# A change to a kernel

A Trainium2 kernel in raw Bass. Each change is traced through the code before it is run; then its result is given, and at the end why.

## The inputs

From the reference program:

~~~python
kernel_name = 'mk_recurrent_d1_jaxref_r8_aba9d5'
~~~

The reference program's inputs, by name, type and shape:

~~~text
L0_attn_x: float32 [4, 512, 128]
L0_attn_Wq: float32 [128, 128]
L0_attn_bq: float32 [128]
L0_attn_Wl: float32 [128, 32]
L0_attn_bl: float32 [32]
L0_attn_Wk: float32 [32, 128]
L0_attn_bk: float32 [128]
L0_attn_Wv: float32 [32, 128]
L0_attn_bv: float32 [128]
L0_attn_Wo: float32 [128, 128]
L0_attn_bo: float32 [128]
L0_ffn_Wqkv: float32 [6, 128, 3072]
L0_ffn_q_scale: float32 [6, 64]
L0_ffn_k_scale: float32 [6, 64]
L0_ffn_Wo: float32 [6, 1024, 128]
L0_ffn_ln_g: float32 [6, 128]
L0_ffn_ln_b: float32 [6, 128]
L0_ffn_W1: float32 [6, 128, 682]
L0_ffn_b1: float32 [6, 682]
L0_ffn_W2: float32 [6, 341, 128]
L0_ffn_b2: float32 [6, 128]
~~~

## The kernel

This version passes the check below. Parts that the changes do not touch are left out, as marked.

~~~python
import concourse.bass as bass
from concourse import mybir
from contextlib import ExitStack
import numpy as np
B, S, D = 4, 512, 128
T = B * S
NT = T // 128
H = 16
DH = D // H
LAT = D // 4
DEPTH = 6
HD = 64
INNER = H * HD
PAIRS = INNER // 128
W = 32
NW = S // W
HID = int(D * 4 * 2 / 3)
HT = HID // 128
TAIL = HID - HT * 128
HN = HT + 1
NU = B * HN
NPAR = 5 + 2 * HN
NEG = -1e30
def gated_stack_kernel(nc, x, wq0, wl0, wk0, wv0, vec0, wog0, qkv, wo, par, w1, w2,
                       rot, mask, const, out):
    f32, bf16 = mybir.dt.float32, mybir.dt.bfloat16
    ALU, ACT, AX = mybir.AluOpType, mybir.ActivationFunctionType, mybir.AxisListType
    ds = bass.ds
    ctx = ExitStack()
    with ctx:
        def sb(name, shape, dt=f32):
            return ctx.enter_context(nc.sbuf_tensor(name, shape, dt))
        def sem(name):
            return ctx.enter_context(nc.semaphore(name))
        xT = sb("xT", [128, T])
        xs = sb("xs", [128, B, S])
        rot_sb = sb("rot_sb", [128, 4, S])
        mask_sb = sb("mask_sb", [128, 1024], bf16)
        const_sb = sb("const_sb", [128, 608])
# ... lines 40 to 47 left out
        wo_sb = sb("wo_sb", [128, 128])
        par_all = sb("par_all", [128, DEPTH * NPAR])
        par_sb = sb("par_sb", [128, NPAR])
        w1_sb = sb("w1_sb", [128, 2 * HID])
        w2_sb = sb("w2_sb", [128, HN, 128])
        big = sb("big", [128, 18 * T])
        def region(n, k=1):
            return big[:, n * T:(n + k) * T]
        qE, kE, uq, uk, xsw, qr, kr, sqq, sqk, P0, P1, oT = (region(n) for n in range(12))
        V = [region(12).rearrange("p (w c) -> p w c", c=128), region(13).rearrange("p (w c) -> p w c", c=128)]
        xsw = xsw.rearrange("p (w c) -> p w c", c=128)
        P = (P0, P1)
        Pv = [t.rearrange("p (h w c) -> p h w c", h=2, c=64) for t in P]
        PD = region(14, 4).rearrange("p (h w s b l) -> p h w s b l", h=2, s=2, b=B, l=W)
        rq_row = sb("rq_row", [128, 2, NW + 1, W])
# ... lines 63 to 66 left out
        SKEW = NW + 2
# ... lines 68 to 85 left out
        PT = [region(n, 2).rearrange("p (c k t) -> p c k t", c=4, k=2) for n in (8, 10, 12)]
# ... lines 87 to 108 left out
        s_dram = nc.dram_tensor("scored_out", [128, T], f32, kind="Internal").ap()
        scratch = nc.dram_tensor("piece_scratch", [2, 3, 128, 512], bf16, kind="Internal").ap()
        X = ctx.enter_context(nc.psum_tensor("X", [128, 2048], f32))
        Y = ctx.enter_context(nc.psum_tensor("Y", [128, 2048], f32))
        def pairs(t, h):
            a = t[:, h]
            return bass.AP(a.tensor, a.offset, [list(a.ap[0]), [W, NW], [1, 2 * W]])
        def bank(t, n, k=1):
            return t[:, 512 * n:512 * (n + k)]
        ld_x, ld_c, ld_w0 = [sem(f"ld_x{q}") for q in range(4)], sem("ld_c"), sem("ld_w0")
        init_v, init_p = sem("init_v"), sem("init_p")
        i_var, i_rstd, i_xn, i_tr, i_xT = (sem(n) for n in ("i_var", "i_rstd", "i_xn", "i_tr", "i_xT"))
        dv = sem("dv")
        a_q, a_lat, a_latA, a_k, a_vmm, a_pc, a_v, a_qf, a_kf = (
            sem(n) for n in ("a_q", "a_lat", "a_latA", "a_k", "a_vmm", "a_pc", "a_v", "a_qf", "a_kf"))
        a_scr, a_st, a_s, a_mx, a_mp, a_mt, a_mr, a_mrow = (
            sem(n) for n in ("a_scr", "a_st", "a_s", "a_mx", "a_mp", "a_mt", "a_mr", "a_mrow"))
        a_rT = sem("a_rT")
        a_sT, a_exp, a_pv, a_raw, a_den, a_rec, a_on, a_acc, a_out = (
            sem(n) for n in ("a_sT", "a_exp", "a_pv", "a_raw", "a_den", "a_rec", "a_on", "a_acc", "a_out"))
        ld_qkv, ld_wo, ld_rot, rot_ok = sem("ld_qkv"), sem("ld_wo"), sem("ld_rot"), sem("rot_ok")
        s_saved, ld_end, pd_zero, pd_ok, sq_ok, xs_zero = (sem(n) for n in ("s_saved", "ld_end", "pd_zero", "pd_ok", "sq_ok", "xs_zero"))
        xs_ok, xsw_ok, par_ok = sem("xs_ok"), sem("xsw_ok"), sem("par_ok")
        p_mm, p_ev = sem("p_mm"), sem("p_ev")
        v_mm, v_ev = sem("v_mm"), sem("v_ev")
        ss_mm, ss_tr, rn_ok, rq_ok, m_ok = (sem(n) for n in ("ss_mm", "ss_tr", "rn_ok", "rq_ok", "m_ok"))
        u_ok, c_ok, sh_ok, r_ok = (sem(n) for n in ("u_ok", "c_ok", "sh_ok", "r_ok"))
        s_mm, s_rd, s_sub, e_ok, d_ok, pn_ok = (sem(n) for n in ("s_mm", "s_rd", "s_sub", "e_ok", "d_ok", "pn_ok"))
        o_mm, o_ev, y_mm, y_add = (sem(n) for n in ("o_mm", "o_ev", "y_mm", "y_add"))
        ld_w = sem("ld_w")
        c_mm, c_ev, var_mm, var_ev, rs_ok, rb_mm, t_ok, xn_ok = (
            sem(n) for n in ("c_mm", "c_ev", "var_mm", "var_ev", "rs_ok", "rb_mm", "t_ok", "xn_ok"))
        h_mm, g_ok, h_ok, z_mm, z_add = (sem(n) for n in ("h_mm", "g_ok", "h_ok", "z_mm", "z_add"))
        f_g, f_p, f_tr, f_o, st = (sem(n) for n in ("f_g", "f_p", "f_tr", "f_o", "st"))
        rs, vr = sem("rs"), sem("vr")
        sm, lo, po = sem("sm"), sem("lo"), sem("po")
        passed = sem("passed")
        block = ctx.enter_context(nc.Block())
        BESIDE = 20
        AHEAD = 32 - BESIDE
        top_slots = (bank(X, 0, 2), bank(X, 2, 2), bank(Y, 0, 2))
        def stand(eng):
            eng.sem_inc(passed, 1)
        @block.sync
        def _(sp):
            xv = x.rearrange("(n p) d -> p n d", p=128)
            for q in range(4):
                sp.dma_start(x_in[:, 4 * q:4 * q + 4, :], xv[:, 4 * q:4 * q + 4, :]).then_inc(ld_x[q], 16)
            sp.dma_start(const_sb[:], const).then_inc(ld_c, 16)
            for dst, src in ((wq0_sb, wq0), (wl0_sb, wl0), (wk0_sb, wk0), (wv0_sb, wv0), (vec0_sb, vec0)):
                sp.dma_start(dst[:], src).then_inc(ld_w0, 16)
            sp.dma_start(wog_sb[:], wog0.rearrange("p (g m) -> p g m", g=4)).then_inc(ld_w0, 16)
            sp.dma_start(mask_f, mask).then_inc(ld_c, 16)
            sp.dma_start(par_all[:], par).then_inc(ld_c, 16)
            sp.dma_start(slab[:], qkv[0]).then_inc(ld_qkv, 16)
            sp.dma_start(wo_sb[:], wo[0]).then_inc(ld_wo, 16)
            sp.dma_start(w1_sb[:], w1[0]).then_inc(ld_w, 16)
            sp.dma_start(w2_sb[:, 0:HT, :], w2[0, 0:HT * 128].rearrange("(j p) n -> p j n", p=128)).then_inc(ld_w, 16)
            sp.dma_start(w2_sb[0:TAIL, HT, :], w2[0, HT * 128:HID]).then_inc(ld_w, 16)
            sp.wait_ge(init_p, 9)
            def stacks(b, par):
                for t in range(2):
                    sp.wait_ge(a_pc, 2 * b + 1 + t)
                    sp.dma_start(scratch[t].rearrange("c p t -> p c t"), pieces[:, t]).then_inc(a_scr, 16)
                sp.wait_ge(a_scr, 32 * b + 32)
                stand(sp)
                sp.wait_ge(a_sT, 32 * b + 32)
                for c in range(3):
                    for p in range(3):
                        sp.dma_start(qst[par][24 * p + 8 * c:24 * p + 8 * c + 8, :, :],
                                     scratch[0, p].rearrange("(r h) t -> r h t", h=H)).then_inc(a_st, 16)
                for c in range(3):
                    sp.dma_start(kst[par][24 * c:24 * c + 24, :, :],
                                 scratch[1].rearrange("c (r h) t -> (c r) h t", h=H)).then_inc(a_st, 16)
                sp.wait_ge(a_mr, b + 1)
                for p in range(3):
                    sp.dma_start(qst[par][96 + p:97 + p, :, :], mrows[16 * p:16 * p + 16, :]).then_inc(a_mrow, 16)
            with sp.Fori(0, B // 2) as j:
                for k in range(2):
                    stacks(2 * j + k, k)
            sp.dma_start(rot_sb[:], rot.rearrange("p (a t) -> p a t", a=4)).then_inc(ld_rot, 16)
            sp.wait_ge(a_out, B + 1)
            sp.dma_start(s_dram, s_new).then_inc(s_saved, 16)
            def next_qkv(it):
                sp.wait_ge(v_mm, 4 * it + 4)
                stand(sp)
                sp.dma_start(slab[:], qkv[it + 1]).then_inc(ld_qkv, 16)
            def next_wo(it):
                sp.wait_ge(y_mm, 4 * it + 4)
                stand(sp)
                sp.dma_start(wo_sb[:], wo[it + 1]).then_inc(ld_wo, 16)
            with sp.Fori(0, DEPTH - 1) as L:
                next_qkv(L * PAIRS)
                next_qkv(L * PAIRS + 1)
                with sp.Fori(0, PAIRS - 2) as hp:
                    next_qkv(L * PAIRS + hp + 2)
                    next_wo(L * PAIRS + hp)
                sp.wait_ge(r_ok, 2 * PAIRS * L + 2 * PAIRS)
                stand(sp)
                sp.dma_start(rot_sb[:], rot.rearrange("p (a t) -> p a t", a=4)).then_inc(ld_rot, 16)
                next_wo(L * PAIRS + PAIRS - 2)
                next_wo(L * PAIRS + PAIRS - 1)
                sp.wait_ge(z_mm, 4 * L + 4)
                stand(sp)
                sp.dma_start(w1_sb[:], w1[L + 1]).then_inc(ld_w, 16)
                sp.dma_start(w2_sb[:, 0:HT, :],
                             w2[L + 1, 0:HT * 128].rearrange("(j p) n -> p j n", p=128)).then_inc(ld_w, 16)
                sp.dma_start(w2_sb[0:TAIL, HT, :], w2[L + 1, HT * 128:HID]).then_inc(ld_w, 16)
            next_qkv((DEPTH - 1) * PAIRS)
            next_qkv((DEPTH - 1) * PAIRS + 1)
            with sp.Fori(0, PAIRS - 3) as hp:
                next_qkv((DEPTH - 1) * PAIRS + hp + 2)
                next_wo((DEPTH - 1) * PAIRS + hp)
            next_wo((DEPTH - 1) * PAIRS + PAIRS - 3)
            next_wo((DEPTH - 1) * PAIRS + PAIRS - 2)
            sp.wait_ge(y_mm, 4 * DEPTH * PAIRS)
            sp.wait_ge(s_saved, 16)
            sp.dma_start(sT, s_dram).then_inc(ld_end, 16)
# ... lines 227 to 233 left out
        def _(pe):
            def mm(o, l, r, start=True, stop=True, **k):
                return pe.matmul(o, l, r, start=start, stop=stop, **k)
            pe.wait_ge(ld_c, 48)
            pe.wait_ge(init_v, 7)
            for n in range(NT):
                pe.wait_ge(i_xn, n + 1)
                pe.transpose(Y[:, n * 128:n * 128 + 128], x_n[:, n, :], ident).then_inc(i_tr, 1)
            pe.wait_ge(ld_w0, 96)
            pe.wait_ge(i_xT, 4)
            pe.sem_inc(a_sT, 64)
            pe.sem_inc(s_mm, 2)
            pe.sem_inc(o_mm, 1)
            def l0_qk(b):
                xb = xT[:, ds(b * S, S)]
                mm(bank(Y, 0), wq0_sb[:], xb).then_inc(a_q, 1)
                mm(bank(Y, 1)[0:LAT], wl0_sb[:], xb).then_inc(a_lat, 1)
                pe.wait_ge(a_latA, b + 1)
                pe.wait_ge(a_qf, b + 1)
                mm(bank(Y, 0), wk0_sb[:], latA[0:LAT, :]).then_inc(a_k, 1)
            def l0_v(b):
                for k in range(4):
                    i = mm(bank(Y, 2)[:, 128 * k:128 * k + 128], latA[0:LAT + 1, 128 * k:128 * k + 128], wv0_sb[:])
                i.then_inc(a_vmm, 1)
            def l0_top(b, par, n):
                h, q = n // 4, n % 4
                if n == 0:
                    pe.wait_ge(a_kf, b + 1)
                    pe.wait_ge(a_st, 192 * b + 192)
                if n >= 2:
                    pe.wait_ge(a_mx, 64 * b + n - 1)
                mm(bank(Y, n % 2), qst[par][0:72, h, 128 * q:128 * q + 128], kst[par][0:72, h, :]).then_inc(a_s, 1)
            def l0_top2(b, par, m, first):
                if m == 0:
                    pe.wait_ge(a_kf, b + 1)
                    pe.wait_ge(a_st, 192 * b + 192)
                if m >= 3:
                    pe.wait_ge(a_mx, 64 * b + 2 * m - 4)
                for n in (2 * m, 2 * m + 1):
                    h, q = n // 4, n % 4
                    mm(top_slots[(m - first) % 3][:, 512 * (n % 2):512 * (n % 2) + 512],
                       qst[par][0:72, h, 128 * q:128 * q + 128], kst[par][0:72, h, :]).then_inc(a_s, 1)
            def l0_rows(b):
                pe.wait_ge(a_mp, b + 1)
                stand(pe)
                for q in range(4):
                    i = pe.transpose(bank(Y, 0).bitcast(bf16)[0:48, 128 * q:128 * q + 128],
                                     mpc[:, q].rearrange("p c h -> p (c h)"), identb[:])
                i.then_inc(a_mt, 1)
                pe.wait_ge(a_mr, b + 1)
# ... lines 284 to 297 left out
            def l0_unit(b, par, lot, c):
                if lot == 0 and c == 0:
                    pe.wait_ge(a_mrow, 48 * b + 48)
                h, n = 4 * (lot // 2) + c, 4 * lot + c
                if n >= 2:
                    pe.wait_ge(a_exp, 32 * b + n - 1)
                for k in range(2):
                    t = 2 * (lot % 2) + k
                    i = mm(bank(X, 2 * (n % 2) + k), kst[par][0:99, h, 128 * t:128 * t + 128], qst[par][0:99, h, :])
                i.then_inc(a_sT, 1)
                if c % 2 and lot:
                    l0_pv(b, lot - 1, c // 2)
            def l0_out(b, g):
                pe.wait_ge(a_on, 4 * b + g + 1)
                if g == 0:
                    pe.wait_ge(a_out, b + 1)
                i = mm(bank(Y, 3), wog_sb[:, g, :], onorm[:, g, :], start=g == 0, stop=g == 3)
                if g == 3:
                    i.then_inc(a_acc, 1)
# ... lines 317 to 346 left out
            YB = (1, 2, 3, 0)
            def project(it, t, ns=range(4)):
                if t == 0:
                    pe.wait_ge(ld_qkv, 16 * it + 16)
                for n in ns:
                    b = YB[n]
                    if t == 0:
                        pe.wait_ge(y_add, 4 * it + n + 1)
                    else:
                        pe.wait_ge(p_ev, 8 * it + n + 1)
                    mm(bank(Y, b), slab[:, t, :], xs[:, b, :]).then_inc(p_mm, 1)
            def project_v(it):
                for w in range(NW):
                    if w % 4 == 0:
                        pe.wait_ge(p_ev, 8 * it + 5 + (3, 0, 1, 2)[w // 4])
                    i = mm(Y[:, 128 * w:128 * w + 128], xsw[:, w, :], slab[:, 2, :])
                    if w % 4 == 3:
                        i.then_inc(v_mm, 1)
            def norms(it):
                pe.wait_ge(v_ev, 4 * it + 1)
                pe.wait_ge(sq_ok, 2 * it + 2)
                for t in range(2):
                    for b in range(B):
                        i = mm(bank(Y, 0)[32 * b:32 * b + 32], headsum[:, t, :], (sqq, sqk)[t][:, S * b:S * b + S],
                               start=t == 0, stop=t == 1)
                i.then_inc(ss_mm, 1)
            BESIDE_S = {(0, 7): (0, 3)}
            def scores(it, beside=False):
                pe.wait_ge(o_ev, 4 * it + 4)
                for n in range(4):
                    mm(bank(X, n), identb[:], mask_sb[:, 512 * (n % 2):512 * (n % 2) + 512])
                pe.wait_ge(r_ok, 2 * it + 2)
                stand(pe)
                for h in range(2):
                    for w in range(NW):
# ... lines 382 to 406 left out
            def out_project(it, next_in_banks):
                pe.wait_ge(ld_wo, 16 * it + 16)
                for n, b in enumerate(YB):
                    pe.wait_ge(o_ev, 4 * it + n + 9)
                    pe.wait_ge(y_add, 4 * it + n + 9)
                    if next_in_banks:
                        pe.wait_ge(v_ev, 4 * it + 9 + b)
                        if b == 0:
                            pe.wait_ge(ss_tr, it + 3)
                    mm(bank(Y, b), wo_sb[:], oT[:, S * n:S * n + S]).then_inc(y_mm, 1)
# ... lines 417 to 423 left out
                def start(it):
                    pe.wait_ge(ss_tr, it + 1)
                    pe.wait_ge(v_ev, 4 * it + 4)
                def step(it, par):
                    pe.wait_ge(s_rd, 2 * it)
                    start(it)
                    project(it + 1, 0, range(3))
                    scores(it, True)
                    project(it + 1, 1, range(0, 4))
                    outputs(it - 1, 1 - par, it)
                    project_v(it + 1)
                    norms(it + 1)
                    out_project(it - 1, True)
# ... lines 437 to 467 left out
                def down(b):
                    if b >= 2:
                        pe.wait_ge(z_add, 4 * L + b + 3)
                    for j in range(HN):
                        pe.wait_ge(h_ok, NU * L + HN * b + j + 1)
                        k = 128 if j < HT else TAIL
                        i = mm(bank(Y, 2 + b % 2), w2_sb[0:k, j, :], hid[0:k, b % 2, j, :], start=j == 0, stop=j == HT)
                    i.then_inc(z_mm, 1)
# ... lines 476 to 494 left out
        def _(act):
            def copy(o, i):
                return act.activation(o, i, ACT.Copy)
# ... lines 498 to 504 left out
            def l0_latent(b):
                act.wait_ge(a_lat, b + 1)
                act.activation(latA[0:LAT, :], bank(Y, 1)[0:LAT], ACT.Identity,
                               bias=vec0_sb[0:LAT, 3:4]).then_inc(a_latA, 1)
            def l0_exps(b):
                for lot in range(8):
                    if lot >= 3:
                        act.wait_ge(a_pv, 8 * b + lot - 2)
                    for c in range(4):
                        n = 4 * lot + c
                        act.wait_ge(a_sT, 32 * b + n + 65)
                        act.activation(PT[lot % 3][:, c], bank(X, 2 * (n % 2), 2).rearrange("p (k t) -> p k t", k=2),
                                       ACT.Exp).then_inc(a_exp, 1)
                act.wait_ge(a_acc, b + 1)
                act.activation(s_new[:, ds(b * S, S)], bank(Y, 3), ACT.Identity, bias=vec0_sb[:, 2:3]).then_inc(a_out, 1)
            l0_latent(0)
            with act.Fori(0, B - 1) as b:
# ... lines 522 to 524 left out
            def project(it, t, ns=range(4), first=False):
                if not first and ns[0] == 0:
                    act.wait_ge(u_ok, 2 * it + t - 1)
                    act.wait_ge(c_ok, 2 * it + t - 1)
                for n in ns:
                    b = (1, 2, 3, 0)[n]
                    act.wait_ge(p_mm, 8 * it + 4 * t + n + 1)
                    copy((qE, kE)[t][:, S * b:S * b + S], bank(Y, b)).then_inc(p_ev, 1)
            def squares(it):
                for t in range(2):
                    act.wait_ge(p_ev, 8 * it + 4 * t + 4)
                    act.activation((sqq, sqk)[t], (qE, kE)[t], ACT.Square).then_inc(sq_ok, 1)
            def diagonal(it, par, bs):
                act.wait_ge(pn_ok, 2 * it + 2)
                act.wait_ge(o_mm, 4 * it + 1)
                for b in bs:
                    r = slice(32 * b, 32 * b + 32)
                    copy(PD[r, :, :, :, b, :].rearrange("p h w s l -> p (h w s) l"),
                         P[par][r].rearrange("p (n l) -> p n l", l=W)).then_inc(pd_ok, 1)
            def project_v(it, par):
                for c in range(4):
                    act.wait_ge(v_mm, 4 * it + c + 1)
                    copy(V[par][:, 4 * c:4 * c + 4, :], bank(Y, c).rearrange("p (w c) -> p w c", c=128)).then_inc(v_ev, 1)
            def exps(it, par, h):
                act.wait_ge(s_sub, 2 * it + h + 1)
                Ph = P[par][:, 1024 * h:1024 * h + 1024]
                act.activation(Ph, Ph, ACT.Exp).then_inc(e_ok, 1)
            def outputs(it):
                for n in range(4):
                    act.wait_ge(o_mm, 4 * it + n + 2)
                    copy(oT[:, S * n:S * n + S], bank(X, n)).then_inc(o_ev, 1)
            def first_step(it):
                project(it + 1, 0)
                project(it + 1, 1)
                squares(it + 1)
                exps(it, 0, 0)
                project_v(it + 1, 1)
                exps(it, 0, 1)
                diagonal(it, 0, (0, 1))
            def step(it, par):
                project(it + 1, 0)
                diagonal(it - 1, 1 - par, (2, 3))
                project(it + 1, 1, (0,))
                exps(it, par, 0)
                project(it + 1, 1, (1, 2, 3))
                exps(it, par, 1)
                squares(it + 1)
                outputs(it - 1)
                project_v(it + 1, 1 - par)
                diagonal(it, par, (0, 1))
            with act.Fori(0, DEPTH) as L:
                act.wait_ge(z_add, 4 * L + 4)
                copy(xs[0:64, :, :], xT[0:64].rearrange("p (b t) -> p b t", b=B)).then_inc(xs_ok, 1)
                act.wait_ge(par_ok, L + 1)
                project(L * PAIRS, 0, first=True)
                project(L * PAIRS, 1, first=True)
                squares(L * PAIRS)
# ... lines 582 to 595 left out
                for b in range(B):
                    act.wait_ge(c_mm, 4 * L + b + 1)
                    act.activation(xsq[:, S * b:S * b + S], bank(Y, b), ACT.Square)
                    act.activation(xc[:, S * b:S * b + S], bank(Y, b), ACT.Identity,
                                   scale=par_sb[:, 2:3]).then_inc(c_ev, 1)
                for b in range(B):
                    act.wait_ge(t_ok, 4 * L + b + 1)
                    act.activation(xn[:, S * b:S * b + S], xn[:, S * b:S * b + S], ACT.Identity,
                                   bias=par_sb[:, 3:4]).then_inc(xn_ok, 1)
                slots = (bank(X, 0, 2), bank(X, 2, 2), bank(Y, 0, 2))
                for n in range(NU):
# ... lines 607 to 611 left out
                    act.activation(gel[0:m, n % 4, :], slots[n % 3][0:m, 512:1024], ACT.Gelu,
                                   bias=par_sb[0:m, 5 + HN + j:6 + HN + j]).then_inc(g_ok, 1)
            for b in range(B):
                if b == 0:
                    act.wait_ge(z_add, 4 * DEPTH + 4)
                act.activation(gate[:, S * b:S * b + S], xT[:, S * b:S * b + S], ACT.Silu).then_inc(f_g, 1)
        @block.vector
        def _(v):
            steps = [0]
            def link(ins, s, base):
                steps[0] += 1
                ins.then_inc(s, 1)
                v.wait_ge(s, base + steps[0])
            def bcast(a, n):
                return a.unsqueeze(2).broadcast_to([128, a.shape[1], n])
            def inverse_root(r, a, t, s, base):
                i32 = mybir.dt.int32
                link(v.tensor_scalar(r.bitcast(i32), a.bitcast(i32), -0.5, float(0x5F3759DF), ALU.mult, ALU.add), s, base)
                for _ in range(4):
                    link(v.tensor_tensor(t, r, r, ALU.mult), s, base)
                    link(v.scalar_tensor_tensor(t, t, -0.5, a, ALU.mult, ALU.mult), s, base)
                    link(v.scalar_tensor_tensor(r, t, 1.5, r, ALU.add, ALU.mult), s, base)
            v.sem_inc(y_add, 12)
            v.sem_inc(z_add, 4)
            v.wait_ge(ld_c, 48)
            v.tensor_copy(identb[:], ident).then_inc(init_v, 1)
            v.tensor_copy(mask_sb[:], mask_f).then_inc(init_v, 1)
            v.memset(red[:], NEG).then_inc(init_v, 1)
# ... lines 640 to 651 left out
            steps[0] = 0
            link(v.tensor_scalar(var0[:], mv[:, :, 1], 1e-5, None, ALU.add), dv, NT)
            inverse_root(rstd0[:], var0[:], var0t[:], dv, NT)
            for n in range(NT):
                v.tensor_scalar(x_n[:, n, :], x_in[:, n, :], mv[:, n, 0:1], rstd0[:, n:n + 1],
                                ALU.subtract, ALU.mult).then_inc(i_xn, 1)
            v.wait_ge(ld_w0, 96)
            def split(t, src, base):
                for c in range(3):
                    link(v.tensor_copy(pieces[:, t, c, :], src), lo, base)
                    if c < 2:
                        link(v.tensor_tensor(src, src, pieces[:, t, c, :], ALU.subtract), lo, base)
            def l0_qk(b):
                steps[0], base = 0, 17 * b
                v.wait_ge(a_q, b + 1)
                link(v.tensor_scalar(qf, bank(Y, 0), vec0_sb[:, 0:1], float(DH) ** -0.5, ALU.add, ALU.mult), lo, base)
                v.sem_inc(a_qf, 1)
                split(0, qf, base)
                v.sem_inc(a_pc, 1)
                v.wait_ge(a_k, b + 1)
                link(v.tensor_scalar(kf, bank(Y, 0), vec0_sb[:, 1:2], None, ALU.add), lo, base)
                v.sem_inc(a_kf, 1)
                split(1, kf, base)
                v.sem_inc(a_pc, 1)
            def l0_v(b):
                v.wait_ge(a_vmm, b + 1)
                v.tensor_copy(V32[:, :, :, 0:DH], bank(Y, 2).rearrange("p (k h c) -> p k h c", k=4, c=DH)).then_inc(a_v, 1)
            def l0_top(b, ns):
                for n in ns:
                    v.wait_ge(a_s, 64 * b + n + 1)
                    v.tensor_reduce(mx0[:, n // 4, n % 4:n % 4 + 1], bank(Y, n % 2), AX.X, ALU.max).then_inc(a_mx, 1)
            def l0_top2(b, ms, first):
                for m in ms:
                    n = 2 * m
                    v.wait_ge(a_s, 64 * b + n + 2)
                    v.tensor_reduce(mx0[:, n // 4, n % 4:n % 4 + 2], top_slots[(m - first) % 3].rearrange("p (q t) -> p q t", q=2),
                                    AX.X, ALU.max).then_inc(a_mx, 2)
# ... lines 689 to 702 left out
            def l0_group(b, g):
                v.wait_ge(a_pv, 8 * b + 2 * g + 2)
                if g:
                    v.wait_ge(a_on, 4 * b + g)
                v.tensor_copy(raw, bank(Y, 2)).then_inc(a_raw, 1)
                v.wait_ge(a_raw, 4 * b + g + 1)
                v.transpose(rawT[:].rearrange("p w c -> p (w c)"), raw).then_inc(a_rT, 1)
                v.wait_ge(a_rT, 4 * b + g + 1)
                v.reciprocal(rq0[:], rawT[:, :, DH]).then_inc(a_den, 1)
                v.wait_ge(a_den, 4 * b + g + 1)
                v.transpose(rden.rearrange("p (w c) -> p w c", c=32), bcast(rq0[:], 32)).then_inc(a_rec, 1)
            def l0_step(b):
                l0_qk(b + 1)
                l0_group(b, 0)
                l0_group(b, 1)
                l0_top(b + 1, range(0, 28 - BESIDE))
                l0_group(b, 2)
                l0_top(b + 1, range(28 - BESIDE, AHEAD))
                l0_group(b, 3)
                l0_top2(b + 1, range(AHEAD // 2, 22), AHEAD // 2)
                l0_v(b + 1)
                l0_top2(b + 1, range(22, 32), AHEAD // 2)
                l0_rows(b + 1)
# ... lines 726 to 733 left out
            def softmax_top(it, par, h):
                Ph = P[par][:, 1024 * h:1024 * h + 1024]
                v.wait_ge(s_mm, 2 * it + h + 1 + 2)
                v.wait_ge(m_ok, 2 * it + h + 1)
                v.tensor_tensor(Ph, X[:, 1024 * h:1024 * h + 1024], Ph, ALU.mult).then_inc(s_rd, 1)
                v.wait_ge(s_rd, 2 * it + h + 1)
                base = 12 * it
                link(v.tensor_reduce(skew(red, h), Ph.rearrange("p (n c) -> p n c", c=32), AX.X, ALU.max,
                                     apply_transpose=True), sm, base)
                link(v.tensor_tensor(mx[:, h, :], red[:, h, 0:NW], red[:, h, NW + 1:2 * NW + 1], ALU.max), sm, base)
                link(v.transpose(mx_row[:, h, 0:NW, :], bcast(mx[:, h, :], 32)), sm, base)
                v.tensor_tensor(Pv[par][:, h], Pv[par][:, h], pairs(mx_row, h), ALU.subtract).then_inc(s_sub, 1)
            def softmax_sums(it, par, h):
                base = 12 * it
                v.wait_ge(e_ok, 2 * it + h + 1)
                link(v.tensor_reduce(skew(rsum, h), P[par][:, 1024 * h:1024 * h + 1024].rearrange("p (n c) -> p n c", c=32),
                                     AX.X, ALU.add, apply_transpose=True), sm, base)
                link(v.tensor_tensor(dn[:, h, :], rsum[:, h, 0:NW], rsum[:, h, NW + 1:2 * NW + 1], ALU.add), sm, base)
                link(v.reciprocal(rd[:, h, :], dn[:, h, :]), sm, base)
                v.transpose(dn_row[:, h, 0:NW, :], bcast(rd[:, h, :], 32)).then_inc(d_ok, 1)
            def skew(t, h):
                return t[:, h, :].rearrange("p (s k) -> p k s", s=2)[:, 0:NW, :]
            SWAP = [(i + 16) % 32 for i in range(32)]
            def cos_part(it, t):
                v.wait_ge(p_ev, 8 * it + 4 * t + 4)
                v.wait_ge(s_mm, 2 * it + 2)
                v.tensor_tensor((qr, kr)[t].rearrange("p (b t) -> p b t", b=B),
                                (qE, kE)[t].rearrange("p (b t) -> p b t", b=B),
                                rot_sb[:, 2 * t:2 * t + 1, :].broadcast_to([128, B, S]), ALU.mult).then_inc(c_ok, 1)
            def sin_part(it, t):
                v.wait_ge(u_ok, 2 * it + t + 1)
                stand(v)
                v.stream_shuffle((uq, uk)[t], (uq, uk)[t], SWAP).then_inc(sh_ok, 1)
            def norms_read(it):
                v.wait_ge(ss_mm, it + 1)
                v.transpose(ss_t[:].rearrange("p w c -> p (w c)"), bank(Y, 0)).then_inc(ss_tr, 1)
            def norms(it):
                v.wait_ge(ss_tr, it + 1)
                c, base, steps[0] = steps[0], 14 * it, 0
                link(v.tensor_scalar(ssg[:], ss_t[:, :, 0:4].rearrange("p w c -> p c w"), 1e-24, None, ALU.max), rs, base)
                flat = "p c w -> p (c w)"
                inverse_root(rn[:].rearrange(flat), ssg[:].rearrange(flat), ssw[:], rs, base)
                assert steps[0] == 14
                steps[0] = c
                for h in range(2):
                    v.transpose(rq_row[:, h, 0:NW, :], bcast(rn[:, h, :], 32)).then_inc(rq_ok, 1)
            xw = xT[:, :].rearrange("p (b w l) -> p w b l", b=B, l=W)
            def add_y(it):
                for n, b in enumerate((1, 2, 3, 0)):
                    v.wait_ge(y_mm, 4 * it + n + 1)
                    v.wait_ge(y_add, 4 * it + n + 9)
                    v.tensor_tensor(xw[:, 4 * n:4 * n + 4], bank(Y, b).rearrange("p (w b l) -> p w b l", w=4, b=B),
                                    xw[:, 4 * n:4 * n + 4], ALU.add).then_inc(y_add, 1)
            def first_step(it):
                steps[0] = 0
                softmax_top(it, 0, 0)
                cos_part(it + 1, 0)
                sin_part(it + 1, 0)
                cos_part(it + 1, 1)
                sin_part(it + 1, 1)
                norms_read(it + 1)
                norms(it + 1)
                softmax_top(it, 0, 1)
                softmax_sums(it, 0, 0)
                softmax_sums(it, 0, 1)
                assert steps[0] == 12
            def step(it, par):
                steps[0] = 0
                softmax_top(it, par, 0)
                softmax_top(it, par, 1)
                cos_part(it + 1, 0)
                softmax_sums(it, par, 0)
                sin_part(it + 1, 0)
                softmax_sums(it, par, 1)
                cos_part(it + 1, 1)
                sin_part(it + 1, 1)
                norms_read(it + 1)
                add_y(it - 1)
                norms(it + 1)
                assert steps[0] == 12
            v.wait_ge(ld_c, 48)
            v.wait_ge(xs_zero, 1)
            v.wait_ge(i_xT, 4)
            v.wait_ge(a_out, B + 1)
            x4 = xT[:, :].rearrange("p (b t) -> p b t", b=B)
            with v.Fori(0, DEPTH) as L:
                v.wait_ge(z_add, 4 * L + 4)
                v.tensor_copy(par_sb[:], par_all[:, ds(L * NPAR, NPAR)]).then_inc(par_ok, 1)
                v.tensor_copy(xs[64:128, :, 1:S], x4[64:128, :, 0:S - 1]).then_inc(xs_ok, 1)
                v.wait_ge(par_ok, L + 1)
                v.wait_ge(ld_rot, 16 * L + 16)
                for t in range(2):
                    r = rot_sb[:, 2 * t:2 * t + 2, :]
                    v.tensor_scalar(r, r, par_sb[:, t:t + 1], None, ALU.mult).then_inc(rot_ok, 1)
                v.wait_ge(xs_ok, 4 * L + 2)
                v.tensor_copy(xsw.rearrange("p w (b l) -> p w b l", b=B),
                              xs[:].rearrange("p b (w l) -> p w b l", w=NW)).then_inc(xsw_ok, 1)
                v.wait_ge(rot_ok, 2 * L + 2)
                cos_part(L * PAIRS, 0)
                sin_part(L * PAIRS, 0)
                cos_part(L * PAIRS, 1)
                sin_part(L * PAIRS, 1)
                norms_read(L * PAIRS)
                norms(L * PAIRS)
                first_step(L * PAIRS)
# ... lines 839 to 865 left out
                for b in range(B):
                    v.wait_ge(rb_mm, 4 * L + b + 1)
                    v.tensor_tensor(xn[:, S * b:S * b + S], bank(Y, b), xc[:, S * b:S * b + S], ALU.mult).then_inc(t_ok, 1)
                slots = (bank(X, 0, 2), bank(X, 2, 2), bank(Y, 0, 2))
                def add_z(b):
                    v.wait_ge(z_mm, 4 * L + b + 1)
                    v.scalar_tensor_tensor(xT[:, S * b:S * b + S], bank(Y, 2 + b % 2), par_sb[:, 4:5],
                                           xT[:, S * b:S * b + S], ALU.add, ALU.add).then_inc(z_add, 1)
                for b in range(B):
                    for j in range(HN):
# ... lines 876 to 880 left out
                        v.scalar_tensor_tensor(hid[0:m, b % 2, j, :], slots[n % 3][0:m, 0:512], par_sb[0:m, 5 + j:6 + j],
                                               gel[0:m, n % 4, :], ALU.add, ALU.mult).then_inc(h_ok, 1)
                        if j == HN - 1 and b:
                            add_z(b - 1)
                add_z(B - 1)
            v.wait_ge(ld_end, 32)
            for b in range(B):
                v.wait_ge(f_g, b + 1)
                v.tensor_tensor(fin[:, S * b:S * b + S], sT[:, S * b:S * b + S], gate[:, S * b:S * b + S], ALU.mult).then_inc(f_p, 1)
            for q in range(4):
                v.wait_ge(f_tr, q + 1)
# ... lines 892 to 894 left out
        def _(pool):
            n = 0
            def fill(a, value):
                nonlocal n
                pool.memset(a, value).then_inc(init_p, 1)
                n += 1
                pool.wait_ge(init_p, n)
            for p in range(2):
                fill(qst[p][64:96, :, :], 0.0)
# ... lines 904 to 907 left out
                    fill(V32[:, :, :, DH:32], 1.0)
            fill(xs[64:128, :, 0:1], 0.0)
            pool.sem_inc(xs_zero, 1)
            pool.wait_ge(init_v, 7)
            with pool.Fori(0, B) as b:
                for g in range(4):
                    pool.wait_ge(a_rec, 4 * b + g + 1)
                    pool.tensor_tensor(onorm[:, g, :], raw, rden, ALU.mult).then_inc(a_on, 1)
            def sin_part(it, t):
                pool.wait_ge(p_ev, 8 * it + 4 * t + 4)
                pool.tensor_tensor((uq, uk)[t].rearrange("p (b t) -> p b t", b=B),
                                   (qE, kE)[t].rearrange("p (b t) -> p b t", b=B),
                                   rot_sb[:, 2 * t + 1:2 * t + 2, :].broadcast_to([128, B, S]), ALU.mult).then_inc(u_ok, 1)
            def join(it, t):
                pool.wait_ge(c_ok, 2 * it + t + 1)
                pool.wait_ge(sh_ok, 2 * it + t + 1)
                pool.tensor_tensor((qr, kr)[t], (qr, kr)[t], (uq, uk)[t], ALU.add).then_inc(r_ok, 1)
            def norms(it, par):
                pool.wait_ge(rs, 14 * it + 14)
                stand(pool)
                pool.tensor_scalar(rk8[:], rn[:, 2:4, :], 8.0, None, ALU.mult).then_inc(po, 1)
                pool.wait_ge(po, it + 1)
                for h in range(2):
                    pool.wait_ge(rq_ok, 2 * it + h + 1)
                    pool.tensor_tensor(Pv[par][:, h], rk8[:, h, :].unsqueeze(2).broadcast_to([128, NW, 64]),
                                       pairs(rq_row, h), ALU.mult).then_inc(m_ok, 1)
            def normalise(it, par, h):
                pool.wait_ge(d_ok, 2 * it + h + 1)
                pool.tensor_tensor(Pv[par][:, h], Pv[par][:, h], pairs(dn_row, h), ALU.mult).then_inc(pn_ok, 1)
            def first_step(it):
                sin_part(it + 1, 0)
                sin_part(it + 1, 1)
                join(it + 1, 0)
                join(it + 1, 1)
                norms(it + 1, 1)
                normalise(it, 0, 0)
                normalise(it, 0, 1)
            def step(it, par):
                sin_part(it + 1, 0)
                sin_part(it + 1, 1)
                normalise(it, par, 0)
                join(it + 1, 0)
                normalise(it, par, 1)
                join(it + 1, 1)
                pool.wait_ge(pd_ok, 4 * it)
                norms(it + 1, 1 - par)
            pool.wait_ge(a_out, B + 1)
            pool.wait_ge(s_saved, 16)
            pool.memset(region(14, 4), 0.0).then_inc(pd_zero, 1)
            pool.wait_ge(pd_zero, 1)
            with pool.Fori(0, DEPTH) as L:
                pool.wait_ge(rot_ok, 2 * L + 2)
                sin_part(L * PAIRS, 0)
                sin_part(L * PAIRS, 1)
                join(L * PAIRS, 0)
                join(L * PAIRS, 1)
                norms(L * PAIRS, 0)
                first_step(L * PAIRS)
                with pool.Fori(0, PAIRS // 2 - 1) as j:
                    for k in range(2):
                        step(L * PAIRS + j * 2 + k + 1, 1 - k)
# ... lines 969 to 971 left out
def _constants():
# ... lines 973 to 975 left out
    t = np.arange(S, dtype=f)
    fr = (t[:, None] * inv[None, :]).astype(f)
    base = ((half + f(0.4 * HD)) / f(1.4 * HD)).astype(f)
    sc = (base[None, :] ** ((t - f(S // 2)) / f(W // 2))[:, None]).astype(f)
# ... lines 980 to 983 left out
    idx, sign = np.tile(idx, 2), np.tile(sign, 2).astype(f)
    rot = []
# ... lines 986 to 988 left out
    rot = np.concatenate(rot, axis=1).astype(f)
# ... lines 990 to 992 left out
    m = np.tile(np.concatenate([own, nxt], axis=1), (1, NW))
    m[:, -W:] = NEG
    mask = np.tile(m, (4, 1)).astype(f)
# ... lines 996 to 1006 left out
def _layout(i):
# ... lines 1008 to 1021 left out
    par = np.zeros((DEPTH, 128, NPAR), f)
    par[:, :, 0] = np.tile(g["L0_ffn_q_scale"][:, order], (1, 2))
    par[:, :, 1] = np.tile(g["L0_ffn_k_scale"][:, order], (1, 2))
# ... lines 1025 to 1029 left out
    rot, mask, const = _constants()
# ... lines 1031 to 1034 left out
        par=par.transpose(1, 0, 2).reshape(128, DEPTH * NPAR), w1=g["L0_ffn_W1"], w2=g["L0_ffn_W2"],
        rot=rot, mask=mask, const=const)
def kernel(**inputs):
    import concourse.bacc as bacc
    from concourse.bass_utils import run_bass_kernel_spmd
    nc = bacc.Bacc("TRN2", target_bir_lowering=False, num_devices=1)
    arrays = {k: np.ascontiguousarray(a) for k, a in _layout(inputs).items()}
    args = {k: nc.dram_tensor(k, a.shape, mybir.dt.from_np(a.dtype), kind="ExternalInput").ap() for k, a in arrays.items()}
    out = nc.dram_tensor("out", (T, D), mybir.dt.float32, kind="ExternalOutput").ap()
    gated_stack_kernel(nc, **args, out=out)
    r = run_bass_kernel_spmd(nc, [arrays], core_ids=[0])
    return r.results[0]["out"].reshape(B, S, D)
~~~

## The check

Each version is built for the chip and then run in the instruction-level simulator with its race detector on. The run must end, and the outputs must be finite and agree with the reference within bounds. A version can fail by a data race, a semaphore race, a deadlock, NaN or inf, wrong values, a read of memory that it has not written, or a refusal by the build. The simulator fills memory that was never written with NaN and refuses most reads of bytes that still belong to an earlier tile.

## Change 1, to the kernel above

~~~diff
--- before.py
+++ after.py
@@ -48,6 +48,8 @@
         wo_sb = sb("wo_sb", [128, 128])
         par_all = sb("par_all", [128, DEPTH * NPAR])
         par_sb = sb("par_sb", [128, NPAR])
+        parsw_all = sb("parsw_all", [128, DEPTH * NPAR])
+        parsw_sb = sb("parsw_sb", [128, 2])
         w1_sb = sb("w1_sb", [128, 2 * HID])
         w2_sb = sb("w2_sb", [128, HN, 128])
         big = sb("big", [128, 18 * T])
@@ -136,6 +138,7 @@
         s_mm, s_rd, s_sub, e_ok, d_ok, pn_ok = (sem(n) for n in ("s_mm", "s_rd", "s_sub", "e_ok", "d_ok", "pn_ok"))
         o_mm, o_ev, y_mm, y_add = (sem(n) for n in ("o_mm", "o_ev", "y_mm", "y_add"))
         ld_w = sem("ld_w")
+        sw_q, sw_k = sem("sw_q"), sem("sw_k")
         c_mm, c_ev, var_mm, var_ev, rs_ok, rb_mm, t_ok, xn_ok = (
             sem(n) for n in ("c_mm", "c_ev", "var_mm", "var_ev", "rs_ok", "rb_mm", "t_ok", "xn_ok"))
         h_mm, g_ok, h_ok, z_mm, z_add = (sem(n) for n in ("h_mm", "g_ok", "h_ok", "z_mm", "z_add"))
@@ -152,6 +155,20 @@
         @block.sync
         def _(sp):
             xv = x.rearrange("(n p) d -> p n d", p=128)
+            def swapped(dst, src, s):
+                for g in range(8):
+                    sp.dma_start(dst[16 * g:16 * g + 16], src[16 * (g ^ 1):16 * (g ^ 1) + 16]).then_inc(s, 16)
+            def load_rot():
+                rv = rot.rearrange("p (a t) -> p a t", a=4)
+                for t in range(2):
+                    sp.dma_start(rot_sb[:, 2 * t, :], rv[:, 2 * t, :]).then_inc(ld_rot, 16)
+                    swapped(rot_sb[:, 2 * t + 1, :], rv[:, 2 * t + 1, :], ld_rot)
+            def swaps(it):
+                for t in range(2):
+                    sp.wait_ge(p_ev, 8 * it + 4 * t + 4)
+                    sp.wait_ge(r_ok, 2 * it + 2)
+                    stand(sp)
+                    swapped((uq, uk)[t], (qE, kE)[t], (sw_q, sw_k)[t])
             for q in range(4):
                 sp.dma_start(x_in[:, 4 * q:4 * q + 4, :], xv[:, 4 * q:4 * q + 4, :]).then_inc(ld_x[q], 16)
             sp.dma_start(const_sb[:], const).then_inc(ld_c, 16)
@@ -160,6 +177,7 @@
             sp.dma_start(wog_sb[:], wog0.rearrange("p (g m) -> p g m", g=4)).then_inc(ld_w0, 16)
             sp.dma_start(mask_f, mask).then_inc(ld_c, 16)
             sp.dma_start(par_all[:], par).then_inc(ld_c, 16)
+            swapped(parsw_all[:], par, ld_c)
             sp.dma_start(slab[:], qkv[0]).then_inc(ld_qkv, 16)
             sp.dma_start(wo_sb[:], wo[0]).then_inc(ld_wo, 16)
             sp.dma_start(w1_sb[:], w1[0]).then_inc(ld_w, 16)
@@ -186,7 +204,7 @@
             with sp.Fori(0, B // 2) as j:
                 for k in range(2):
                     stacks(2 * j + k, k)
-            sp.dma_start(rot_sb[:], rot.rearrange("p (a t) -> p a t", a=4)).then_inc(ld_rot, 16)
+            load_rot()
             sp.wait_ge(a_out, B + 1)
             sp.dma_start(s_dram, s_new).then_inc(s_saved, 16)
             def next_qkv(it):
@@ -198,14 +216,16 @@
                 stand(sp)
                 sp.dma_start(wo_sb[:], wo[it + 1]).then_inc(ld_wo, 16)
             with sp.Fori(0, DEPTH - 1) as L:
-                next_qkv(L * PAIRS)
-                next_qkv(L * PAIRS + 1)
+                for k in range(2):
+                    swaps(L * PAIRS + k)
+                    next_qkv(L * PAIRS + k)
                 with sp.Fori(0, PAIRS - 2) as hp:
+                    swaps(L * PAIRS + hp + 2)
                     next_qkv(L * PAIRS + hp + 2)
                     next_wo(L * PAIRS + hp)
-                sp.wait_ge(r_ok, 2 * PAIRS * L + 2 * PAIRS)
+                sp.wait_ge(r_ok, 2 * PAIRS * L + 2 * PAIRS + 2)
                 stand(sp)
-                sp.dma_start(rot_sb[:], rot.rearrange("p (a t) -> p a t", a=4)).then_inc(ld_rot, 16)
+                load_rot()
                 next_wo(L * PAIRS + PAIRS - 2)
                 next_wo(L * PAIRS + PAIRS - 1)
                 sp.wait_ge(z_mm, 4 * L + 4)
@@ -214,11 +234,14 @@
                 sp.dma_start(w2_sb[:, 0:HT, :],
                              w2[L + 1, 0:HT * 128].rearrange("(j p) n -> p j n", p=128)).then_inc(ld_w, 16)
                 sp.dma_start(w2_sb[0:TAIL, HT, :], w2[L + 1, HT * 128:HID]).then_inc(ld_w, 16)
-            next_qkv((DEPTH - 1) * PAIRS)
-            next_qkv((DEPTH - 1) * PAIRS + 1)
+            for k in range(2):
+                swaps((DEPTH - 1) * PAIRS + k)
+                next_qkv((DEPTH - 1) * PAIRS + k)
             with sp.Fori(0, PAIRS - 3) as hp:
+                swaps((DEPTH - 1) * PAIRS + hp + 2)
                 next_qkv((DEPTH - 1) * PAIRS + hp + 2)
                 next_wo((DEPTH - 1) * PAIRS + hp)
+            swaps(DEPTH * PAIRS - 1)
             next_wo((DEPTH - 1) * PAIRS + PAIRS - 3)
             next_wo((DEPTH - 1) * PAIRS + PAIRS - 2)
             sp.wait_ge(y_mm, 4 * DEPTH * PAIRS)
@@ -234,7 +257,7 @@
         def _(pe):
             def mm(o, l, r, start=True, stop=True, **k):
                 return pe.matmul(o, l, r, start=start, stop=stop, **k)
-            pe.wait_ge(ld_c, 48)
+            pe.wait_ge(ld_c, 176)
             pe.wait_ge(init_v, 7)
             for n in range(NT):
                 pe.wait_ge(i_xn, n + 1)
@@ -375,7 +398,7 @@
                 pe.wait_ge(o_ev, 4 * it + 4)
                 for n in range(4):
                     mm(bank(X, n), identb[:], mask_sb[:, 512 * (n % 2):512 * (n % 2) + 512])
-                pe.wait_ge(r_ok, 2 * it + 2)
+                pe.wait_ge(r_ok, 2 * it + 4)
                 stand(pe)
                 for h in range(2):
                     for w in range(NW):
@@ -575,7 +598,7 @@
             with act.Fori(0, DEPTH) as L:
                 act.wait_ge(z_add, 4 * L + 4)
                 copy(xs[0:64, :, :], xT[0:64].rearrange("p (b t) -> p b t", b=B)).then_inc(xs_ok, 1)
-                act.wait_ge(par_ok, L + 1)
+                act.wait_ge(par_ok, 2 * L + 2)
                 project(L * PAIRS, 0, first=True)
                 project(L * PAIRS, 1, first=True)
                 squares(L * PAIRS)
@@ -633,7 +656,7 @@
                     link(v.scalar_tensor_tensor(r, t, 1.5, r, ALU.add, ALU.mult), s, base)
             v.sem_inc(y_add, 12)
             v.sem_inc(z_add, 4)
-            v.wait_ge(ld_c, 48)
+            v.wait_ge(ld_c, 176)
             v.tensor_copy(identb[:], ident).then_inc(init_v, 1)
             v.tensor_copy(mask_sb[:], mask_f).then_inc(init_v, 1)
             v.memset(red[:], NEG).then_inc(init_v, 1)
@@ -753,17 +776,12 @@
                 v.transpose(dn_row[:, h, 0:NW, :], bcast(rd[:, h, :], 32)).then_inc(d_ok, 1)
             def skew(t, h):
                 return t[:, h, :].rearrange("p (s k) -> p k s", s=2)[:, 0:NW, :]
-            SWAP = [(i + 16) % 32 for i in range(32)]
             def cos_part(it, t):
                 v.wait_ge(p_ev, 8 * it + 4 * t + 4)
                 v.wait_ge(s_mm, 2 * it + 2)
                 v.tensor_tensor((qr, kr)[t].rearrange("p (b t) -> p b t", b=B),
                                 (qE, kE)[t].rearrange("p (b t) -> p b t", b=B),
                                 rot_sb[:, 2 * t:2 * t + 1, :].broadcast_to([128, B, S]), ALU.mult).then_inc(c_ok, 1)
-            def sin_part(it, t):
-                v.wait_ge(u_ok, 2 * it + t + 1)
-                stand(v)
-                v.stream_shuffle((uq, uk)[t], (uq, uk)[t], SWAP).then_inc(sh_ok, 1)
             def norms_read(it):
                 v.wait_ge(ss_mm, it + 1)
                 v.transpose(ss_t[:].rearrange("p w c -> p (w c)"), bank(Y, 0)).then_inc(ss_tr, 1)
@@ -788,9 +806,7 @@
                 steps[0] = 0
                 softmax_top(it, 0, 0)
                 cos_part(it + 1, 0)
-                sin_part(it + 1, 0)
                 cos_part(it + 1, 1)
-                sin_part(it + 1, 1)
                 norms_read(it + 1)
                 norms(it + 1)
                 softmax_top(it, 0, 1)
@@ -803,15 +819,13 @@
                 softmax_top(it, par, 1)
                 cos_part(it + 1, 0)
                 softmax_sums(it, par, 0)
-                sin_part(it + 1, 0)
                 softmax_sums(it, par, 1)
                 cos_part(it + 1, 1)
-                sin_part(it + 1, 1)
                 norms_read(it + 1)
                 add_y(it - 1)
                 norms(it + 1)
                 assert steps[0] == 12
-            v.wait_ge(ld_c, 48)
+            v.wait_ge(ld_c, 176)
             v.wait_ge(xs_zero, 1)
             v.wait_ge(i_xT, 4)
             v.wait_ge(a_out, B + 1)
@@ -819,20 +833,19 @@
             with v.Fori(0, DEPTH) as L:
                 v.wait_ge(z_add, 4 * L + 4)
                 v.tensor_copy(par_sb[:], par_all[:, ds(L * NPAR, NPAR)]).then_inc(par_ok, 1)
+                v.tensor_copy(parsw_sb[:], parsw_all[:, ds(L * NPAR, 2)]).then_inc(par_ok, 1)
                 v.tensor_copy(xs[64:128, :, 1:S], x4[64:128, :, 0:S - 1]).then_inc(xs_ok, 1)
-                v.wait_ge(par_ok, L + 1)
-                v.wait_ge(ld_rot, 16 * L + 16)
+                v.wait_ge(par_ok, 2 * L + 2)
+                v.wait_ge(ld_rot, 288 * L + 288)
                 for t in range(2):
-                    r = rot_sb[:, 2 * t:2 * t + 2, :]
-                    v.tensor_scalar(r, r, par_sb[:, t:t + 1], None, ALU.mult).then_inc(rot_ok, 1)
+                    for r, c in ((rot_sb[:, 2 * t, :], par_sb), (rot_sb[:, 2 * t + 1, :], parsw_sb)):
+                        v.tensor_scalar(r, r, c[:, t:t + 1], None, ALU.mult).then_inc(rot_ok, 1)
                 v.wait_ge(xs_ok, 4 * L + 2)
                 v.tensor_copy(xsw.rearrange("p w (b l) -> p w b l", b=B),
                               xs[:].rearrange("p b (w l) -> p w b l", w=NW)).then_inc(xsw_ok, 1)
-                v.wait_ge(rot_ok, 2 * L + 2)
+                v.wait_ge(rot_ok, 4 * L + 4)
                 cos_part(L * PAIRS, 0)
-                sin_part(L * PAIRS, 0)
                 cos_part(L * PAIRS, 1)
-                sin_part(L * PAIRS, 1)
                 norms_read(L * PAIRS)
                 norms(L * PAIRS)
                 first_step(L * PAIRS)
@@ -908,19 +921,20 @@
                     fill(V32[:, :, :, DH:32], 1.0)
             fill(xs[64:128, :, 0:1], 0.0)
             pool.sem_inc(xs_zero, 1)
+            pool.sem_inc(r_ok, 2)
             pool.wait_ge(init_v, 7)
             with pool.Fori(0, B) as b:
                 for g in range(4):
                     pool.wait_ge(a_rec, 4 * b + g + 1)
                     pool.tensor_tensor(onorm[:, g, :], raw, rden, ALU.mult).then_inc(a_on, 1)
             def sin_part(it, t):
-                pool.wait_ge(p_ev, 8 * it + 4 * t + 4)
+                pool.wait_ge((sw_q, sw_k)[t], 128 * it + 128)
                 pool.tensor_tensor((uq, uk)[t].rearrange("p (b t) -> p b t", b=B),
-                                   (qE, kE)[t].rearrange("p (b t) -> p b t", b=B),
+                                   (uq, uk)[t].rearrange("p (b t) -> p b t", b=B),
                                    rot_sb[:, 2 * t + 1:2 * t + 2, :].broadcast_to([128, B, S]), ALU.mult).then_inc(u_ok, 1)
             def join(it, t):
                 pool.wait_ge(c_ok, 2 * it + t + 1)
-                pool.wait_ge(sh_ok, 2 * it + t + 1)
+                pool.wait_ge(u_ok, 2 * it + t + 1)
                 pool.tensor_tensor((qr, kr)[t], (qr, kr)[t], (uq, uk)[t], ALU.add).then_inc(r_ok, 1)
             def norms(it, par):
                 pool.wait_ge(rs, 14 * it + 14)
@@ -956,7 +970,7 @@
             pool.memset(region(14, 4), 0.0).then_inc(pd_zero, 1)
             pool.wait_ge(pd_zero, 1)
             with pool.Fori(0, DEPTH) as L:
-                pool.wait_ge(rot_ok, 2 * L + 2)
+                pool.wait_ge(rot_ok, 4 * L + 4)
                 sin_part(L * PAIRS, 0)
                 sin_part(L * PAIRS, 1)
                 join(L * PAIRS, 0)
~~~

### Trace

1. The diff, hunk by hunk.
 - SBUF: `parsw_all` [128, 66] and `parsw_sb` [128, 2] are new. Semaphores: `sw_q`, `sw_k` are new.
 - SP helpers: `swapped` (eight 16-partition DMAs), `load_rot` (into `rot_sb`), `swaps(it)` (from `qE`/`kE` into `uq`/`uk`).
 - SP: `swapped(parsw_all[:], par, ld_c)`; both rot loads become `load_rot()`; `swaps` is placed in the layer loop and in the last-layer tail; the rot reload wait on `r_ok` is raised by 2.
 - PE: `ld_c` 48 becomes 176; `scores` waits `r_ok` 2·it+4.
 - ACT: `par_ok` wait becomes 2L+2.
 - DVE: `ld_c` 176; `sin_part` and its shuffle are removed; a second parameter copy; four rot scalings; `ld_rot` 288L+288; `rot_ok` 4L+4.
 - Pool: `sem_inc(r_ok, 2)`; `sin_part` waits `sw_*` and works in place on `uq`/`uk`; `join` waits `u_ok`; `rot_ok` 4L+4.

2. Is the arithmetic preserved? Before, u[p] = qE[p]·sin[p]·par[p] was shuffled by `[(i + 16) % 32 ...]`, so partition p ended with qE[s]·sin[s]·par[s], where s is p with its 16-block exchanged inside 32. Now `src[16 * (g ^ 1):...]` exchanges blocks 0↔1, 2↔3, 4↔5, 6↔7. Hence uq[p] = qE[s], the sine table holds sin[s], and `parsw_sb` holds par[s]. The product at p is the same. The cosine row `rot_sb[:, 2t]` is loaded straight and scaled by `par_sb`. `ds(L * NPAR, 2)` picks columns 0 and 1, the q and k scales. Values agree.

3. Counts. `ld_c` has three whole DMAs (48) plus eight (128), giving 176, and the three printed waits say 176. `load_rot` is 2·(1+8) = 18 DMAs, 288; the DVE waits 288 at L=0 and 1728 at L=5, and there are six loads in all (one at first, five in the loop). Each `swaps` adds 128 to `sw_q` and 128 to `sw_k`; Pool waits 128·it+128, so 128, 256, ..., 6144 at it=47. `par_ok` rises by 2 per layer and `rot_ok` by 4. Any other wait on these would sit in left-out lines and is not guessed at.

4. Can a sum on one DMA semaphore be met by a mixture? The Trainium skill's DMA page warns that two DMAs in flight on one semaphore can fill each other's count. Each wait here is for the full total of all DMAs issued so far, provided the next group is not yet in flight. `swaps(it+1)` waits `r_ok` 2·it+4, which is both joins of `it`; those follow `u_ok`, which follows `sw_*` at 128·it+128. For `ld_rot`, the reload waits for the layer's last join, long after the DVE's wait. No mixture can occur.

5. `r_ok` base. `pool.sem_inc(r_ok, 2)` runs before the layer loop. After the joins of `it`, the value is 2+2(it+1) = 2·it+4, as `scores` now asks. `swaps(0)` asks 2, met by the base alone; join(0) depends on `swaps(0)` and so cannot come earlier. `swaps(1)` asks 4, join(0) done. The rot reload at L=0 asks 18: 2 plus 16 joins. All three waits are shifted consistently.

6. Who reads and overwrites `qE`/`kE`? SP waits `p_ev` 8·it+4·t+4, so all four evictions of that t are finished; ACT increments t=0 before t=1 in both `first_step` and `step`. May ACT's next eviction overtake the DMA's reading? `act.wait_ge(u_ok, 2 * it + t - 1)`: for it=1, t=0 it asks 1, that is `sin_part(0,0)`, which waited for `sw_q` 128. For t=1 it asks 2, hence `sw_k` 128. The overwrite is therefore behind the DMA. For `first=True`, ACT waits `z_add`, which lies behind the previous layer's scores and joins.

7. Who writes and reads `uq`/`uk`? DMA writes, then Pool multiplies after the full `sw` count, then `join` reads after `wait_ge(u_ok, 2 * it + t + 1)`, so the Pool-to-Pool read has its semaphore. The next DMA write waits for the `r_ok` of both joins. FFN reuse of those regions comes after `scores` of pair 7, behind its `r_ok`; the next layer's first swap follows `p_ev`, behind `z_add`. Chain complete.

8. First write into regions 2 and 3 after layer 0. SP waits `a_out` B+1 before the loop. Pool formerly wrote `uq` only after `s_saved` 16, whereas the swap DMA does not wait `s_saved`. Could `s_new` lie in regions 2-3 while it is being stored? Its definition is in lines 68-85, left out. Pool's wait for `s_saved` stands directly before `memset(region(14, 4), 0.0)`, which points at regions 14-17, and PT's 8-13 are live while `s_new` is being written. This stays a residual doubt with no printed line making it a fault.

9. Deadlock, SP order. Loop trip hp: `swaps(hp+2)`, `next_qkv(hp+2)`, `next_wo(hp)`. Trip hp=0 needs p_ev 20 then 24, and r_ok 6 (join 1). Join(1) is in Pool's `first_step`, after `sin_part(1)`, whose swaps were issued earlier. Middle trip hp=3: `swaps(5)` stands behind `next_wo(2)`, i.e. `out_project(2)` at the end of PE `step(3)`; projection 5 and its swap belong to step 4. `out_project(2)` waits on V and norms of pair 4 and on Pool's normalise of earlier pairs, none on swap 5. Last trip hp=5: `swaps(7)` stands behind `next_wo(4)`, which ends step 5, before step 6.

10. Pool's `step(it)` now blocks in `sin_part(it+1,1)` before `normalise(it)`. It needs `p_ev` of all k banks of it+1, as before, from ACT project and `exps(it,0)`; `exps` needs `s_sub` from the DVE, which precedes `d_ok` and needs no normalise of `it`. No cycle. The tail: hp 0..4 does swaps 2..6, then `swaps(DEPTH * PAIRS - 1)` is 47, before `next_wo` of offsets 5 and 6. Swaps 0..47 each occur once.

11. Layer edge: the reload waits for join 7, then `next_wo(6)` and `(7)`. Join 7 needs `out_project` only up to 4, whose weights are loaded. `rot_sb`'s last readers (`cos_part`, `sin_part`) precede the joins, so the reload meets no live reader.

12. Removed DVE waits on `u_ok` and increments of `sh_ok`: the one printed `sh_ok` wait, in `join`, is replaced. The DVE's write of `qr` keeps its `s_mm` wait. `parsw_sb` is read after `par_ok` 2L+2 and is rewritten one layer later, after `rot_ok` was waited by the same engine.

13. Legality and space: DMAs move f32 to f32 from SP with partitions only in dim 0, which the Trainium skill's DMA page requires; Pool touches SBUF alone; the scalars are [128, 1] f32. Growth is 272 bytes per partition and two semaphores, giving 104 in all.

14. Weighing: every new edge closes. The riskiest access is the swap DMA into `uq`, closed by `sp.wait_ge(r_ok, 2 * it + 2)` and, for its source, by ACT's `u_ok` wait. What remains is the unseen place of `s_new` and unseen waits on the changed semaphores. The forecast is that the version passes.

Verdict before the run: it passes the check (chance of passing: 80 in 100).

### Result

The version failed with a data race.

~~~text
RaceCondition: Single-core race (core 0)
WRITE(rq_row) without proper synchronization with prior op READ(rq_row) which is Pool instruction #42, but this WRITE is only synchronized with Pool instructions through #41.
Prior Instruction I-5620 :  PL TensorTensor wait:S[rq_ok]>=R[Pool_tmp_5602] out=[dt.float32@big_set+19456:[[36864, 128], [1, 1024]]] in=[dt.float32@rk8_set+16:[[32, 128], [1, 16], [0, 64]], dt.float32@rq_row_set+544:[[1088, 128], [32, 16], [1, 64]]] op=AluOpType.mult  update:S[m_ok]++1
Current Instruction I-4789 : DVE StreamTranspose out=[dt.float32@rq_row_set+544:[[1088, 128], [1, 512]]] in=[dt.float32@rn_set+16:[[64, 128], [1, 16], [0, 32]]]  update:S[rq_ok]++1
~~~

## Trying a fix

The message: the DVE's `StreamTranspose` into `rq_row` at +544, the second half, may overwrite what Pool instruction #42, the `m_ok` product of half 1, still reads; the DVE is ordered only behind #41. The write fits `norms(it + 1)` in the DVE's `first_step`. Before it, `softmax_top(it, 0, 0)` waits `m_ok` 2·it+1, which covers half 0 alone; `softmax_top(it, 0, 1)`, which waits 2·it+2, comes after. The deleted `sin_part(it + 1, ...)` waited `u_ok`, incremented behind Pool's `norms(it)`, and so closed this by accident. Step 12 weighed that deletion without `rq_row`. The repair can put `m_ok` 2·it+2 ahead of `norms(it + 1)`. Moving the existing second `softmax_top` forward does so without a new wait; the printed `step` already has that order.

~~~diff
--- before.py
+++ after.py
@@ -809,6 +809,6 @@
                 cos_part(it + 1, 1)
                 norms_read(it + 1)
+                softmax_top(it, 0, 1)
                 norms(it + 1)
-                softmax_top(it, 0, 1)
                 softmax_sums(it, 0, 0)
                 softmax_sums(it, 0, 1)
~~~

`softmax_top(it, 0, 1)` now waits for both Pool products of `it` before either half of `rq_row` is rewritten. `norms` saves and restores `steps`, so the `sm` and `rs` counts stay. No cycle appears: half 1 of `m_ok` rests on the earlier `norms(it)`, and `cos_part(it + 1, 0)` has already waited for both score halves. `dn_row` stays closed through `pn_ok` and `e_ok`. The left-out lines, the place of `s_new` among them, remain the risk. Chance of passing: 84 in 100.

The patched version passed the check.

The pass bears out that the second `m_ok` wait was missing ahead of `norms(it + 1)`; the patched version was not run on a chip. The patch cures the fault and keeps the whole change. It gives up the order in which the DVE ran that `norms` before it reduced the second score half. `norms` carries no `m_ok` wait of its own, so its cover is the order of calls. For the layer prologue's call, that order likely rests on the left-out lines 839 to 865.

## Why change 1 failed

A write over bytes that another engine reads must be ordered after that read has completed, by a wait on the read itself or on something that completes after it. The Trainium skill's architecture overview says that engines run in parallel and synchronize only through semaphores, and calls unsynchronised access a real hazard. Before the change, `v.wait_ge(u_ok, 2 * it + t + 1)` supplied that order, since Pool issues the counted product after its `norms`. A chip could read overwritten scales if Pool ran late.

The trace in hindsight. Step 12 went wrong. It says "Removed DVE waits on `u_ok` and increments of `sh_ok`", then follows only `sh_ok` and the `qr` write. It assumed without checking that the `u_ok` wait protected nothing else that mattered. No step visited `rq_row`, `rn` or `m_ok`.

Step 14's "every new edge closes" looks only at what was added, and the lost edge was an old one. Its "What remains is the unseen place of `s_new` and unseen waits on the changed semaphores" is therefore false, and so is its forecast. The counts in steps 3 and 5 recount correctly. The doubt of step 8 about `s_new` was not what the message reports; the patched version leaves that placement as it was and passes.

To carry over. When a change removes a cross-engine wait along with the instruction it served, list every later access, on that engine or behind it, that the wait also ordered after the other engine's earlier accesses to the same bytes; here it is a write after a read. Recheck each against the remaining waits, in every differently ordered step such as `first_step`.
